# A change to a kernel

A Trainium2 kernel in raw Bass. Each change is traced through the code before it is run; then its result is given, and at the end why.

## The inputs

From the reference program:

~~~python
kernel_name = 'mk_adj_ffn_d1_adj_r2_e00a68'
~~~

The reference program's inputs, by name, type and shape:

~~~text
x: float32 [10000, 128]
adj: float32 [10000, 10000]
L0_gnn_item_feat: float32 [10000, 128]
L0_gnn_W_item: float32 [128, 128]
L0_gnn_b_item: float32 [128]
L0_gnn_W_user: float32 [128, 128]
L0_gnn_b_user: float32 [128]
L0_ffn_gate_w: float32 [128, 8]
L0_ffn_gate_b: float32 [8]
L0_ffn_w1: float32 [8, 128, 512]
L0_ffn_b1: float32 [8, 512]
L0_ffn_w2: float32 [8, 512, 128]
L0_ffn_b2: float32 [8, 128]
~~~

## The kernel

This version passes the check below. Parts that the changes do not touch are left out, as marked.

~~~python
import concourse.bass as bass
from concourse import mybir
from contextlib import ExitStack
P = 128
T = 10000
N = 10000
D = 128
E = 8
F = 512
FC = F // P
C = 1563
EPS = 1e-5
U = 500
NB = T // U
TP = 125
TJ = U // TP
KT = N // P
REST = N - KT * P
CT = 2
FULL = KT // CT
CHUNKS = FULL + 1
PER_ROW = 26
RAW = 10
SPLIT = 5
AHEAD = 2
ROWS = 112
BLOCKS = 14
CP = ROWS * BLOCKS
GROUPS = [4, 4, 3, 3]
GFIRST = [0, 4, 8, 11]
G = len(GROUPS)
LEAD = 2
DOWN_LAG = 2
STORE_LAG = 3
W = 132
MEAN, RSTD, PROB, TOKEN = 128, 129, 130, 131
NOWHERE = 1 << 20
IDENT, TRI, ONES, REV, EOFF, TOK0, CONST_W = 0, 128, 256, 384, 416, 448, 452
WIT, WUT, BITEM, ITREST, GATEW, GATEB, BUSER, B1, B2, WEIGHT_W = 0, 128, 256, 384, 400, 408, 440, 441, 473, 481
def build(nc, adj_main, adj_rest, x, item_t, const, weights, w1, w2, out):
    f32, f32r, i32 = mybir.dt.float32, mybir.dt.float32r, mybir.dt.int32
    ALU, ACT, AX = mybir.AluOpType, mybir.ActivationFunctionType, mybir.AxisListType.X
    slots = nc.dram_tensor("slots", (E * CP, W), f32, kind="Internal").ap()
    x_v = x.rearrange("(u p j) d -> u p j d", p=TP, j=TJ)
    out_v = out.rearrange("(u p j) d -> u p j d", p=TP, j=TJ)
    slots_v = slots.rearrange("(e p b) w -> e p b w", e=E, p=ROWS)
    slots_b = slots.rearrange("(e p b) w -> e b p w", e=E, p=ROWS)
    y_all = nc.dram_tensor("y_all", (E, P, CP), f32, kind="Internal").ap()
    def wait_alone(engine, semaphore, value):
        if type(value) is not int:
            engine.compute_val(value)
        engine.wait_ge(consts_in, 32)
        engine.wait_ge(semaphore, value)
    def stream(ctx, cst, wgt):
        def sb(name, shape, dt=f32):
            return ctx.enter_context(nc.sbuf_tensor(name, shape, dt))
        def pb(name, shape):
            return ctx.enter_context(nc.psum_tensor(name, shape, f32))
        def sem(name):
            return ctx.enter_context(nc.semaphore(name))
# ... lines 61 to 69 left out
        pay = sb("pay", [TP, TJ, W])
# ... lines 71 to 74 left out
        mv2 = sb("mv2", [TP, TJ, 2])
        std1 = sb("std1", [TP, TJ])
        std2 = sb("std2", [TP, TJ])
        rstd1 = sb("rstd1", [TP, TJ])
        xn1 = sb("xn1", [TP, TJ, D])
        xn2 = sb("xn2", [TP, TJ, D])
        xn1t = sb("xn1t", [P, U])
        xn2t = sb("xn2t", [P, U])
        rt = sb("rt", [P, U])
# ... lines 84 to 95 left out
        before = sb("before", [TP, TJ, E])
# ... lines 97 to 106 left out
        ps_x2 = pb("ps_x2", [P, U])
# ... lines 108 to 119 left out
        st2_ready, mv2_ready, std2_ready, rstd2_ready = sem("st2_ready"), sem("mv2_ready"), sem("std2_ready"), sem("rstd2_ready")
# ... lines 121 to 126 left out
        ROUTE_STEPS = 16
        ident = cst[:, IDENT:IDENT + P]
        def blocks(e, body):
            body(0, 0)
            body(1, 1)
            with e.Fori(1, NB // 2) as i:
                body(i * 2, 0)
                body(i * 2 + 1, 1)
        def tiles(c):
            return CT if c < FULL else 1
        def source(c):
            return raw[c % RAW][:] if c < FULL else raw_rest[:]
        block = ctx.enter_context(nc.Block())
        @block.sync
        def _(sp):
            sp.dma_start(cst[:], const).then_inc(consts_in, 16)
            sp.dma_start(wgt[:], weights).then_inc(consts_in, 16)
            def load_item(c):
                if c >= 4:
                    sp.wait_ge(h_made, c - 3)
                sp.dma_start(itm[c % 4][:], item_t[:, c * CT * P:(c + 1) * CT * P]).then_inc(itm_full[c % 4], 16)
            def body(u, par):
                first = type(u) is int and u == 0
                if not (type(u) is int and u < 2):
                    sp.wait_ge(x1_ready, u - 1)
                sp.dma_start(xin[par][:], x_v[u]).then_inc(x_full[par], 16)
                for c in range(FULL):
                    if first:
                        load_item(c)
                    if not (first and c < RAW):
                        sp.wait_ge(lo_ready, u * CHUNKS + (c - RAW + 1))
                    row, at = c * CT // PER_ROW, c * CT % PER_ROW
                    sp.dma_start(raw[c % RAW][:], adj_main[u, row, :, at * U:(at + CT) * U]).then_inc(raw_full[c % RAW], 16)
                    if c == 10:
                        if first:
                            sp.wait_ge(zeroed, 1)
                        else:
                            sp.wait_ge(lo_ready, u * CHUNKS)
                        sp.dma_start(raw_rest[0:REST, :], adj_rest[u, :, :]).then_inc(rest_full, 16)
                    if c == 6 and not (type(u) is int and u < 2):
                        store_x1(u - 2)
                    if first and c % 4 == 3 and c // 4 < E:
                        if c == 3:
                            sp.wait_ge(fill_set, 2)
                        sp.dma_start(slots_v[c // 4], fill[:].unsqueeze(1).to_broadcast([ROWS, BLOCKS, W])).then_inc(filled, 16)
            def store_x1(v):
                wait_alone(sp, most_ready, v + 1)
                sp.wait_ge(consts_in, 32)
                most = sp.value_load(most_i[0:1, 0:1])
                with sp.If(most > C):
                    sp.dma_start(out_v[v], pay[:, :, 0:D]).then_inc(x1_stored, 16)
                with sp.Else():
                    sp.sem_inc(x1_stored, 16)
            blocks(sp, body)
            sp.dma_start(w1r_0[:], w1[0]).then_inc(w_first, 16)
            sp.dma_start(w2r_0[:], w2[0].rearrange("(f p) d -> p f d", p=P)).then_inc(w_first, 16)
            store_x1(NB - 2)
            store_x1(NB - 1)
            sp.wait_ge(x1_stored, 16 * NB)
            sp.wait_ge(w_first, 32)
        @block.scalar
        def _(act):
            def h_high(c):
                act.wait_ge(h_made, c + 1)
                rows, n, at = (P, CT * D, c * CT * D) if c < FULL else (REST, D, KT * D)
                nc.scalar.activation(h_hi[0:rows, at:at + n], ps_h[c % 2][0:rows, 0:n], ACT.Copy).then_inc(hhi_ready, 1)
# ... lines 193 to 201 left out
            def relu(v, par):
                act.wait_ge(chunk_done, (v + 1) * CHUNKS)
                if not (type(v) is int and v == 0):
                    act.wait_ge(relu_turned, v)
                nc.scalar.activation(rt[:], acc[par][:], ACT.Relu, bias=wgt[:, BUSER:BUSER + 1]).then_inc(relu_ready, 1)
            def std_1(u):
                act.wait_ge(mv1_ready, u + 1)
                nc.scalar.activation(std1[:], mv1[:, :, 1], ACT.Sqrt, bias=eps[0:TP, :]).then_inc(std1_ready, 1)
            def std_2(v):
                act.wait_ge(mv2_ready, v + 1)
                nc.scalar.activation(std2[:], mv2[:, :, 1], ACT.Sqrt, bias=eps[0:TP, :]).then_inc(std2_ready, 1)
            def copy_xn1t(u):
                act.wait_ge(xn1_turned, u + 1)
                if not (type(u) is int and u == 0):
                    act.wait_ge(user_added, u)
                nc.scalar.activation(xn1t[:], ps_x1[:], ACT.Copy).then_inc(xn1t_ready, 1)
            def copy_xn2t(v):
                act.wait_ge(xn2_turned, v + 1)
                if not (type(v) is int and v == 0):
                    act.wait_ge(logits_made, v)
                nc.scalar.activation(xn2t[:], ps_x2[:], ACT.Copy).then_inc(xn2t_ready, 1)
            def exp_(v):
                act.wait_ge(shifted_ready, v + 1)
                nc.scalar.activation(ex[:], logit[:], ACT.Exp).then_inc(exp_ready, 1)
            def body(u, par):
                first = type(u) is int and u == 0
                for c in range(CHUNKS):
                    split_high(u, c)
                    if first and c + 1 < CHUNKS:
                        h_high(c + 1)
                    if c == 3 and not first:
                        relu(u - 1, 1 - par)
                    if c == 13:
                        std_1(u)
                        if not first:
                            std_2(u - 1)
                    if c == 23:
                        copy_xn1t(u)
                    if c == 20 and not first:
                        copy_xn2t(u - 1)
                    if c == 26 and not first:
                        exp_(u - 1)
# ... lines 244 to 252 left out
        def _(dve):
# ... lines 254 to 264 left out
            def h_low(c):
                dve.wait_ge(hhi_ready, c + 1)
                rows, n, at = (P, CT * D, c * CT * D) if c < FULL else (REST, D, KT * D)
                nc.vector.tensor_tensor(h_lo[0:rows, at:at + n], ps_h[c % 2][0:rows, 0:n],
                                        h_hi[0:rows, at:at + n].bitcast(f32), ALU.subtract).then_inc(hlo_ready, 1)
            def split_low(u, c):
                dve.wait_ge(hi_ready, u * CHUNKS + (c + 1))
                n = tiles(c) * U
                nc.vector.tensor_tensor(a_lo[c % SPLIT][:, 0:n], source(c), a_hi[c % SPLIT][:, 0:n].bitcast(f32),
                                        ALU.subtract).then_inc(lo_ready, 1)
# ... lines 275 to 283 left out
            def norm_1(u, par):
                dve.wait_ge(std1_ready, u + 1)
                nc.vector.reciprocal(rstd1[:], std1[:]).then_inc(rstd1_ready, 1)
                dve.wait_ge(rstd1_ready, u + 1)
                if not (type(u) is int and u == 0):
# ... lines 289 to 292 left out
                last.then_inc(xn1_ready, 1)
            def add_x1(v, par):
                dve.wait_ge(relu_turned, v + 1)
                if not (type(v) is int and v == 0):
                    dve.wait_ge(scattered, v * (16 * TJ))
                    dve.wait_ge(x1_stored, v * 16)
                nc.vector.tensor_tensor(pay[:, :, 0:D], ps_r[:], xin[par][:], ALU.add).then_inc(x1_ready, 1)
            def stats_2(v):
                dve.wait_ge(x1_ready, v + 1)
# ... lines 302 to 307 left out
                last.then_inc(mv2_ready, 1)
            def norm_2(v):
                dve.wait_ge(std2_ready, v + 1)
                nc.vector.tensor_copy(pay[:, :, MEAN], mv2[:, :, 0])
                nc.vector.reciprocal(pay[:, :, RSTD], std2[:]).then_inc(rstd2_ready, 1)
                dve.wait_ge(rstd2_ready, v + 1)
                if not (type(v) is int and v == 0):
                    dve.wait_ge(xn2_turned, v)
                for j in range(TJ):
                    last = nc.vector.tensor_scalar(xn2[:, j, :], pay[:, j, 0:D], mv2[:, j, 0:1], pay[:, j, RSTD:RSTD + 1],
                                                   ALU.subtract, ALU.mult)
                last.then_inc(xn2_ready, 1)
            def wide(a):
                return a.unsqueeze(2).to_broadcast([TP, TJ, E])
            steps = [0]
            def step(v, instruction):
                steps[0] += 1
                instruction.then_inc(route, 1)
                dve.wait_ge(route, v * ROUTE_STEPS + steps[0])
# ... lines 327 to 333 left out
            def softmax(v):
                dve.wait_ge(exp_ready, v + 1)
                step(v, nc.vector.reduce_sum(esum[:], ex[:], AX))
                step(v, nc.vector.reciprocal(rsum[:], esum[:]))
                step(v, nc.vector.tensor_tensor(prob[:], ex[:], wide(rsum[:]), ALU.mult))
                step(v, nc.vector.reduce_max(pay[:, :, PROB], prob[:], AX))
            def choose(v):
                step(v, nc.vector.tensor_tensor(cand[:], prob[:], wide(pay[:, :, PROB]), ALU.is_equal))
                step(v, nc.vector.tensor_tensor(cand[:], cand[:], cst[0:TP, REV:REV + TJ * E].rearrange("p (j e) -> p j e", e=E), ALU.mult))
                step(v, nc.vector.reduce_max(cmax[:], cand[:], AX))
            def count_rows(v):
                step(v, nc.vector.tensor_tensor(onehot[:], cand[:], wide(cmax[:]), ALU.is_equal))
                nc.vector.reduce_sum(rowsum[:], onehot[:].rearrange("p j e -> p e j"), AX).then_inc(rowsum_ready, 1)
            def place(v):
                dve.wait_ge(counts_made, v + 1)
                step(v, nc.vector.tensor_tensor(before[:, 0, :], ps_l[:, 32:32 + E], carry[:], ALU.add))
                for j in range(1, TJ):
                    step(v, nc.vector.tensor_tensor(before[:, j, :], before[:, j - 1, :], onehot[:, j - 1, :], ALU.add))
            def address(v):
                nc.vector.tensor_tensor(carry[:], carry[:], ps_l[:, 40:40 + E], ALU.add)
                nc.vector.tensor_scalar(over[:], before[:], float(C), float(NOWHERE), ALU.is_ge, ALU.mult)
                step(v, nc.vector.tensor_tensor(where[:], before[:], cst[0:TP, EOFF:EOFF + TJ * E].rearrange("p (j e) -> p j e", e=E), ALU.add))
                step(v, nc.vector.tensor_tensor(where[:], where[:], over[:], ALU.add))
# ... lines 357 to 367 left out
            def body(u, par):
                first = type(u) is int and u == 0
                for c in range(CHUNKS):
                    split_low(u, c)
                    if first and c + 1 < CHUNKS:
                        h_low(c + 1)
                    if c == 2:
                        stats_1(u, par)
                    if c == 17:
                        norm_1(u, par)
                    if not first:
                        if c == 8:
                            add_x1(u - 1, 1 - par)
                        if c == 10:
                            stats_2(u - 1)
                        if c == 15:
                            norm_2(u - 1)
                        if c == 24:
                            gate_shift(u - 1)
                        if c == 27:
                            softmax(u - 1)
                        if c == 28:
                            choose(u - 1)
                        if c == 29:
                            count_rows(u - 1)
                        if c == 32:
                            place(u - 1)
                        if c == 33:
                            address(u - 1)
                        if c == 34:
                            slots_of(u - 1)
# ... lines 399 to 411 left out
        def _(pe):
# ... lines 413 to 424 left out
            def products(u, par, c):
# ... lines 426 to 437 left out
                last.then_inc(chunk_done, 1)
            def user_part(u, par):
                pe.wait_ge(xn1t_ready, u + 1)
                nc.tensor.matmul(acc[par][:], wgt[:, WUT:WUT + D], xn1t[:], start=False, stop=False).then_inc(user_added, 1)
            def turn_xn1(u):
                pe.wait_ge(xn1_ready, u + 1)
                for j in range(TJ):
                    last = nc.tensor.transpose(ps_x1[:, j * TP:(j + 1) * TP], xn1[:, j, :], ident[0:TP, 0:TP])
                last.then_inc(xn1_turned, 1)
            def turn_relu(v):
                pe.wait_ge(relu_ready, v + 1)
                for j in range(TJ):
                    last = nc.tensor.transpose(ps_r[:, j, :], rt[:, j * TP:(j + 1) * TP], ident)
                last.then_inc(relu_turned, 1)
            def turn_xn2(v):
                pe.wait_ge(xn2_ready, v + 1)
                for j in range(TJ):
                    last = nc.tensor.transpose(ps_x2[:, j * TP:(j + 1) * TP], xn2[:, j, :], ident[0:TP, 0:TP])
                last.then_inc(xn2_turned, 1)
            def logits(v):
                pe.wait_ge(xn2t_ready, v + 1)
                for j in range(TJ):
                    last = nc.tensor.matmul(ps_l[:, j * E:(j + 1) * E], xn2t[:, j * TP:(j + 1) * TP], wgt[:, GATEW:GATEW + E],
                                            start=True, stop=True)
                last.then_inc(logits_made, 1)
            def count(v):
                pe.wait_ge(rowsum_ready, v + 1)
                nc.tensor.matmul(ps_l[:, 32:32 + E], cst[0:TP, TRI:TRI + TP], rowsum[:], start=True, stop=True)
                nc.tensor.matmul(ps_l[:, 40:40 + E], cst[0:TP, ONES:ONES + TP], rowsum[:], start=True, stop=True).then_inc(counts_made, 1)
            def body(u, par):
                first = type(u) is int and u == 0
                for c in range(CHUNKS):
                    if first and c + AHEAD < CHUNKS:
                        make_h(c + AHEAD)
                    products(u, par, c)
                    if c == 19:
                        turn_xn1(u)
                    if c == 26:
                        user_part(u, par)
                    if not first:
                        if c == 5:
                            turn_relu(u - 1)
                        if c == 17:
                            turn_xn2(u - 1)
                        if c == 21:
                            logits(u - 1)
                        if c == 30:
                            count(u - 1)
# ... lines 486 to 494 left out
        def _(pool):
            def scatter(v):
                wait_alone(pool, slots_ready, v + 1)
                for j in range(TJ):
                    nc.gpsimd.indirect_dma_start(slots, bass.IndirectOffsetOnAxis(ap=slot_i[:, j:j + 1], axis=0),
                                                 pay[:, j, :], None, bounds_check=E * CP - 1,
                                                 oob_is_err=False).then_inc(scattered, 16)
            pool.wait_ge(filled, 16 * E)
            with pool.Fori(0, NB) as v:
                scatter(v)
            pool.wait_ge(scattered, 16 * TJ * NB)
    def experts(ctx, cst, wgt):
        def sb(name, shape, dt=f32):
            return ctx.enter_context(nc.sbuf_tensor(name, shape, dt))
        def pb(name, shape):
            return ctx.enter_context(nc.psum_tensor(name, shape, f32))
        def sem(name):
            return ctx.enter_context(nc.semaphore(name))
        GC = max(GROUPS) * ROWS
# ... lines 514 to 516 left out
        w1l = [sb(f"w1l{i}", [P, F], f32r) for i in range(2)]
        w2h = [sb(f"w2h{i}", [P, FC, D], f32r) for i in range(2)]
        w2l = [sb(f"w2l{i}", [P, FC, D], f32r) for i in range(2)]
        natx = [sb(f"natx{i}", [ROWS, BLOCKS, W]) for i in range(2)]
        natr = [sb(f"natr{i}", [ROWS, BLOCKS, W]) for i in range(2)]
        xs = [sb(f"xs{i}", [ROWS, BLOCKS, D]) for i in range(2)]
        xh = [sb(f"xh{i}", [P, CP], f32r) for i in range(2)]
        xl = [sb(f"xl{i}", [P, CP], f32r) for i in range(2)]
        hr = [sb(f"hr{i}", [P, FC, GC]) for i in range(2)]
        hh = [sb(f"hh{i}", [P, FC, n * ROWS], f32r) for i, n in enumerate(GROUPS)]
        hl = [sb(f"hl{i}", [P, FC, n * ROWS], f32r) for i, n in enumerate(GROUPS)]
        yt = [sb(f"yt{i}", [P, GC]) for i in range(2)]
        shift = [sb(f"shift{i}", [ROWS, BLOCKS]) for i in range(2)]
        ysum = sb("ysum", [P, E * G])
        yzero = sb("yzero", [P, E * G])
        ybad = sb("ybad", [P, E * G])
        ybads = sb("ybads", [P, 1])
        res = [sb(f"res{i}", [ROWS, n, D]) for i, n in enumerate(GROUPS)]
        ps_1 = [pb(f"ps_1{i}", [P, GC]) for i in range(FC)]
        ps_x = pb("ps_x", [P, GC])
        ps_y = pb("ps_y", [P, GC])
        ps_o = [pb(f"ps_o{i}", [ROWS, 4, D]) for i in range(2)]
        w_full = [sem(f"w_full{i}") for i in range(2)]
        natx_full = [sem(f"natx_full{i}") for i in range(2)]
        natx_first = sem("natx_first")
        natr_full = [sem(f"natr_full{i}") for i in range(2)]
        whi_ready, wlo_ready, xs_ready, x_turned = sem("whi_ready"), sem("wlo_ready"), sem("xs_ready"), sem("x_turned")
        xh_ready, xl_ready, up_made, relu_done = sem("xh_ready"), sem("xl_ready"), sem("up_made"), sem("relu_done")
        hh_ready, hl_ready, down_made, yt_ready = sem("hh_ready"), sem("hl_ready"), sem("down_made"), sem("yt_ready")
        y_turned, res_ready, shift_ready = sem("y_turned"), sem("res_ready"), sem("shift_ready")
        y_stored = [sem(f"y_stored{i}") for i in range(2)]
        flagging, bad_counted = sem("flagging"), sem("bad_counted")
        written = [sem(f"written{i}") for i in range(G)]
        ident = cst[:, IDENT:IDENT + P]
        def each(e, body):
            body(0, 0)
            with e.Fori(0, (E - 2) // 2) as i:
                body(i * 2 + 1, 1)
                body(i * 2 + 2, 0)
            body(E - 1, 1)
        def at(n, least):
            return not (type(n) is int and n < least)
        def of(e, par):
            return (e // 2 + 1) * 16 if type(e) is int else (e + (2 - par)) * 8
        def cols(g):
            return GFIRST[g] * ROWS, GROUPS[g] * ROWS
        def ahead(e, q, g, lead, do):
            if g + lead < G:
                do(e, q, g + lead)
            elif not (type(e) is int and e == E - 1):
                do(e + 1, 1 - q, g + lead - G)
        def behind(e, q, g, lag, do):
            if g >= lag:
                do(e, q, g - lag)
            elif not (type(e) is int and e == 0):
                do(e - 1, 1 - q, g - lag + G)
        def finish(e, q, g, do):
            if type(e) is int and e == E - 1 and g > 0:
                if g == 1:
                    do(e - 1, 1 - q, G - 2)
                    do(e - 1, 1 - q, G - 1)
                else:
                    do(e, q, g - DOWN_LAG)
            else:
                behind(e, q, g, DOWN_LAG + 1, do)
        block = ctx.enter_context(nc.Block())
        @block.sync
        def _(sp):
            def load_w(e, q):
                if at(e, 2):
                    sp.wait_ge(wlo_ready, e - 1)
                sp.dma_start(w1r[q][:], w1[e]).then_inc(w_full[q], 16)
                sp.dma_start(w2r[q][:], w2[e].rearrange("(f p) d -> p f d", p=P)).then_inc(w_full[q], 16)
            def load_x(e, q):
                if at(e, 2):
                    sp.wait_ge(xs_ready, e * G - G)
                sp.dma_start(natx[q][:], slots_v[e]).then_inc(natx_full[q], 16)
            def load_r(e, q):
                if at(e, 2):
                    for g in range(G):
                        wait_alone(sp, written[g], (e - 1) * (16 * GROUPS[g]))
                sp.dma_start(natr[q][:], slots_v[e]).then_inc(natr_full[q], 16)
            def store_y(e, q, g):
                c0, n = cols(g)
                sp.wait_ge(yt_ready, e * G + (g + 1))
                sp.dma_start(y_all[e, :, c0:c0 + n], yt[g % 2][:, 0:n]).then_inc(y_stored[g % 2], 16)
            def body(e, q):
                if not (type(e) is int and e == E - 1):
                    load_x(e + 1, 1 - q)
                    load_w(e + 1, 1 - q)
                for g in range(G):
                    behind(e, q, g, STORE_LAG, store_y)
                    if g == 1:
                        load_r(e, q)
            sp.dma_start(natx[0][:, 0:GROUPS[0], :], slots_v[0, :, 0:GROUPS[0], :]).then_inc(natx_first, 16)
            sp.dma_start(natx[0][:, GROUPS[0]:, :], slots_v[0, :, GROUPS[0]:, :]).then_inc(natx_full[0], 16)
            each(sp, body)
            for g in range(G - STORE_LAG, G):
                store_y(E - 1, 1, g)
            for b in range(2):
                sp.wait_ge(y_stored[b], 16 * E * G // 2)
        @block.scalar
        def _(act):
            def w_high(e, q):
                if not (type(e) is int and e == 0):
                    act.wait_ge(w_full[q], of(e, q) * 2 - (1 - q) * 32)
                if at(e, 2):
                    act.wait_ge(down_made, e * G - G)
                nc.scalar.activation(w1h[q][:], w1r[q][:], ACT.Copy)
                nc.scalar.activation(w2h[q][:], w2r[q][:], ACT.Copy).then_inc(whi_ready, 1)
            def x_high(e, q, g):
                c0, n = cols(g)
                act.wait_ge(x_turned, e * G + (g + 1))
                if at(e, 2):
                    act.wait_ge(up_made, e * (G * FC) - G * FC)
                nc.scalar.activation(xh[q][:, c0:c0 + n], ps_x[:, 0:n], ACT.Copy).then_inc(xh_ready, 1)
            def relu(e, q, g):
                _, n = cols(g)
                if not (type(e) is int and e == 0 and g < 2):
                    act.wait_ge(hl_ready, e * G + (g - 1))
                for f in range(FC):
                    wait_alone(act, up_made, e * (G * FC) + (g * FC + f + 1))
                    nc.scalar.activation(hr[g % 2][:, f, 0:n], ps_1[f][:, 0:n], ACT.Relu,
                                         bias=b1_of(e, f)).then_inc(relu_done, 1)
            def y_out(e, q, g):
                _, n = cols(g)
                wait_alone(act, down_made, e * G + (g + 1))
                if not (type(e) is int and e == 0 and g < 2):
                    wait_alone(act, y_turned, e * G + (g - 1))
                    wait_alone(act, y_stored[g % 2], (e * 2 + g // 2) * 16)
                nc.scalar.activation(yt[g % 2][:, 0:n], ps_y[:, 0:n], ACT.Identity,
                                     bias=b2_of(e), accum_out=sum_of(e, g)).then_inc(yt_ready, 1)
            def b1_of(e, f):
                o = e * FC + (B1 + f)
                return wgt[:, o:o + 1] if type(e) is int else wgt[:, bass.ds(o, 1)]
            def sum_of(e, g):
                o = e * G + g
                return ysum[:, o:o + 1] if type(e) is int else ysum[:, bass.ds(o, 1)]
            def normalise(e, q, g):
                if type(e) is int and e == 0 and g < 2:
                    act.wait_ge(shift_ready, g + 1)
                if g == 0 and at(e, 1):
                    act.wait_ge(shift_ready, e + 2)
                    if at(e, 2):
                        act.wait_ge(x_turned, e * G - G)
                for k in range(GFIRST[g], GFIRST[g] + GROUPS[g]):
                    last = nc.scalar.activation(xs[q][:, k, :], natx[q][:, k, 0:D], ACT.Identity,
                                                scale=natx[q][:, k, RSTD:RSTD + 1], bias=shift[q][:, k:k + 1])
                last.then_inc(xs_ready, 1)
            def b2_of(e):
                o = e + B2
                return wgt[:, o:o + 1] if type(e) is int else wgt[:, bass.ds(o, 1)]
            def body(e, q):
                for g in range(G):
                    relu(e, q, g)
                    ahead(e, q, g, LEAD, x_high)
                    ahead(e, q, g, LEAD + 1, normalise)
                    behind(e, q, g, DOWN_LAG, y_out)
                    if g == 1 and not (type(e) is int and e == E - 1):
                        w_high(e + 1, 1 - q)
            w_high(0, 0)
            for g in range(LEAD):
                normalise(0, 0, g)
            for g in range(LEAD):
                x_high(0, 0, g)
            normalise(0, 0, LEAD)
            each(act, body)
            for g in range(G - DOWN_LAG, G):
                y_out(E - 1, 1, g)
        @block.vector
        def _(dve):
            def w_low(e, q):
                dve.wait_ge(whi_ready, e + 1)
                nc.vector.tensor_tensor(w1l[q][:], w1r[q][:], w1h[q][:].bitcast(f32), ALU.subtract)
                nc.vector.tensor_tensor(w2l[q][:], w2r[q][:], w2h[q][:].bitcast(f32), ALU.subtract).then_inc(wlo_ready, 1)
            def x_low(e, q, g):
                c0, n = cols(g)
                dve.wait_ge(xh_ready, e * G + (g + 1))
                nc.vector.tensor_tensor(xl[q][:, c0:c0 + n], ps_x[:, 0:n], xh[q][:, c0:c0 + n].bitcast(f32),
                                        ALU.subtract).then_inc(xl_ready, 1)
# ... lines 697 to 703 left out
                dve.wait_ge(hh_ready, e * G + (g + 1))
                nc.vector.tensor_tensor(hl[g][:], hr[b][:, :, 0:n], hh[g][:].bitcast(f32),
                                        ALU.subtract).then_inc(hl_ready, 1)
            def shifts(e, q):
                dve.wait_ge(natx_full[q], of(e, q))
                if at(e, 2):
                    dve.wait_ge(xs_ready, e * G - G)
                shifts_of(q, 0, BLOCKS)
            def shifts_of(q, b0, b1):
                nc.vector.scalar_tensor_tensor(out=shift[q][:, b0:b1], in0=natx[q][:, b0:b1, MEAN], scalar=-1.0,
                                               in1=natx[q][:, b0:b1, RSTD], op0=ALU.mult, op1=ALU.mult).then_inc(shift_ready, 1)
            def result(e, q, g):
                b = g % 2
                if g == 0:
                    dve.wait_ge(natr_full[q], of(e, q))
                dve.wait_ge(y_turned, e * G + (g + 1))
                if at(e, 1):
                    dve.wait_ge(written[g], e * (16 * GROUPS[g]))
                for k in range(GROUPS[g]):
                    row = natr[q][:, GFIRST[g] + k, :]
                    last = nc.vector.scalar_tensor_tensor(out=res[g][:, k, :], in0=ps_o[b][:, k, :], scalar=row[:, PROB:PROB + 1],
                                                          in1=row[:, 0:D], op0=ALU.mult, op1=ALU.add)
                last.then_inc(res_ready, 1)
            def body(e, q):
                others = not (type(e) is int and e == E - 1)
                for g in range(G):
                    ahead(e, q, g, LEAD, x_low)
                    if g == 0 and others:
                        shifts(e + 1, 1 - q)
                    if g == 2 and others:
                        w_low(e + 1, 1 - q)
                    soon = type(e) is int and e == E - 1 and g > 1
                    if soon:
                        finish(e, q, g, result)
                    split_h(e, g)
                    if not soon:
                        finish(e, q, g, result)
            w_low(0, 0)
            dve.wait_ge(natx_first, 16)
            shifts_of(0, 0, GROUPS[0])
            dve.wait_ge(natx_full[0], 16)
            shifts_of(0, GROUPS[0], BLOCKS)
            for g in range(LEAD):
                x_low(0, 0, g)
            each(dve, body)
            for g in range(G - DOWN_LAG, G):
                result(E - 1, 1, g)
            dve.wait_ge(yt_ready, E * G)
            nc.vector.tensor_scalar(yzero[:], ysum[:], 0.0, None, ALU.mult).then_inc(flagging, 1)
            dve.wait_ge(flagging, 1)
            nc.vector.tensor_scalar(ybad[:], yzero[:], 0.0, None, ALU.not_equal).then_inc(flagging, 1)
            dve.wait_ge(flagging, 2)
            nc.vector.reduce_sum(ybads[:], ybad[:], AX).then_inc(flagging, 1)
            dve.wait_ge(bad_counted, 1)
            nc.vector.tensor_copy(not_finite[:], ps_x[0:1, 0:1]).then_inc(flagging, 1)
        @block.tensor
        def _(pe):
            def turn_x(e, q, g):
                pe.wait_ge(xs_ready, e * G + (g + 1))
                if not (type(e) is int and e == 0 and g == 0):
                    pe.wait_ge(xl_ready, e * G + g)
                for k in range(GROUPS[g]):
                    last = nc.tensor.transpose(ps_x[:, k * ROWS:(k + 1) * ROWS], xs[q][:, GFIRST[g] + k, :],
                                               ident[0:ROWS, 0:ROWS])
                last.then_inc(x_turned, 1)
            def up(e, q, g):
                c0, n = cols(g)
                if g == 0:
                    pe.wait_ge(wlo_ready, e + 1)
                pe.wait_ge(xl_ready, e * G + (g + 1))
                for f in range(FC):
                    if not (type(e) is int and e == 0 and g == 0):
                        pe.wait_ge(relu_done, e * (G * FC) + ((g - 1) * FC + f + 1))
                    wh, wl = w1h[q][:, f * P:(f + 1) * P], w1l[q][:, f * P:(f + 1) * P]
                    o = ps_1[f][:, 0:n]
                    nc.tensor.matmul(o, wh, xh[q][:, c0:c0 + n], start=True, stop=False)
                    nc.tensor.matmul(o, wh, xl[q][:, c0:c0 + n], start=False, stop=False)
                    nc.tensor.matmul(o, wl, xh[q][:, c0:c0 + n], start=False, stop=True).then_inc(up_made, 1)
            def down(e, q, g):
                _, n = cols(g)
                pe.wait_ge(hl_ready, e * G + (g + 1))
                if not (type(e) is int and e == 0 and g == 0):
                    pe.wait_ge(yt_ready, e * G + g)
                for f in range(FC):
                    o = ps_y[:, 0:n]
                    hi, lo = hh[g][:, f, :], hl[g][:, f, :]
                    nc.tensor.matmul(o, w2h[q][:, f, :], hi, start=(f == 0), stop=False)
                    nc.tensor.matmul(o, w2h[q][:, f, :], lo, start=False, stop=False)
                    last = nc.tensor.matmul(o, w2l[q][:, f, :], hi, start=False, stop=(f == FC - 1))
                last.then_inc(down_made, 1)
            def turn_y(e, q, g):
                b = g % 2
                pe.wait_ge(yt_ready, e * G + (g + 1))
                if not (type(e) is int and e == 0 and g < 2):
                    pe.wait_ge(res_ready, e * G + (g - 1))
                for k in range(GROUPS[g]):
                    last = nc.tensor.transpose(ps_o[b][:, k, :], yt[b][:, k * ROWS:(k + 1) * ROWS], ident)
                last.then_inc(y_turned, 1)
            def body(e, q):
                for g in range(G):
                    up(e, q, g)
                    ahead(e, q, g, LEAD, turn_x)
                    behind(e, q, g, DOWN_LAG, down)
                    finish(e, q, g, turn_y)
            for g in range(LEAD):
                turn_x(0, 0, g)
            each(pe, body)
            for g in range(G - DOWN_LAG, G):
                down(E - 1, 1, g)
                turn_y(E - 1, 1, g)
            pe.wait_ge(flagging, 3)
            nc.tensor.matmul(ps_x[0:1, 0:1], ybads[:], cst[:, ONES:ONES + 1], start=True, stop=True).then_inc(bad_counted, 1)
        @block.gpsimd
        def _(pool):
            def write(e, q, g):
                wait_alone(pool, res_ready, e * G + (g + 1))
                for k in range(GROUPS[g]):
                    token = natr[q][:].bitcast(i32)[:, GFIRST[g] + k, TOKEN:TOKEN + 1]
                    nc.gpsimd.indirect_dma_start(out, bass.IndirectOffsetOnAxis(ap=token, axis=0), res[g][:, k, :], None,
                                                 bounds_check=T - 1, oob_is_err=False).then_inc(written[g], 16)
            def body(e, q):
                for g in range(G):
                    finish(e, q, g, write)
            each(pool, body)
            for g in range(G - DOWN_LAG, G):
                write(E - 1, 1, g)
            for g in range(G):
                pool.wait_ge(written[g], E * 16 * GROUPS[g])
    def guard(ctx, cst):
        def sb(name, shape, dt=f32):
            return ctx.enter_context(nc.sbuf_tensor(name, shape, dt))
        yb = sb("yb", [P, ROWS])
        row = sb("row", [ROWS, W])
# ... lines 837 to 842 left out
        ps = ctx.enter_context(nc.psum_tensor("ps", [ROWS, D], f32))
        loaded, turned, guarding, rewritten, block_free = [
            ctx.enter_context(nc.semaphore(n)) for n in ("loaded", "turned", "guarding", "rewritten", "block_free")]
        STEPS = 5
        def every(engine, body):
            flag = engine.value_load(not_finite[0:1, 0:1])
            with engine.If(flag > 0):
                with engine.Fori(0, E) as e:
                    with engine.Fori(0, BLOCKS) as b:
                        body(e, b, e * BLOCKS + (b + 1))
        block = ctx.enter_context(nc.Block())
        @block.sync
        def _(sp):
            def body(e, b, k):
                sp.wait_ge(block_free, k)
                sp.dma_start(yb[:], y_all[e, :, bass.ds(b * ROWS, ROWS)]).then_inc(loaded, 16)
                sp.dma_start(row[:], slots_b[e, b]).then_inc(loaded, 16)
            every(sp, body)
        @block.tensor
        def _(pe):
            def body(e, b, k):
                pe.wait_ge(loaded, k * 32)
                nc.tensor.transpose(ps[:], yb[:], cst[:, IDENT:IDENT + P]).then_inc(turned, 1)
            every(pe, body)
        @block.vector
        def _(dve):
            def body(e, b, k):
                def step(i, instruction):
                    instruction.then_inc(guarding, 1)
                    wait_alone(dve, guarding, k * STEPS + (i - STEPS))
                wait_alone(dve, turned, k)
                step(1, nc.vector.tensor_scalar(y[:], ps[:], row[:, PROB:PROB + 1], None, ALU.mult))
                nc.vector.tensor_scalar(above[:], y[:], 0.0, 1e4, ALU.is_gt, ALU.mult)
                nc.vector.tensor_scalar(below[:], y[:], 0.0, 1e4, ALU.is_lt, ALU.mult)
                step(2, nc.vector.tensor_tensor(less[:], y[:], y[:], ALU.subtract))
                nc.vector.tensor_scalar(finite[:], less[:], 0.0, None, ALU.is_equal)
                step(3, nc.vector.tensor_tensor(fixed[:], above[:], below[:], ALU.subtract))
                step(4, nc.vector.copy_predicated(fixed[:], finite[:], y[:]))
                step(5, nc.vector.tensor_tensor(fixed[:], fixed[:], row[:, 0:D], ALU.add))
            every(dve, body)
        @block.gpsimd
        def _(pool):
            pool.sem_inc(block_free, 1)
            def body(e, b, k):
                wait_alone(pool, guarding, k * STEPS)
                nc.gpsimd.indirect_dma_start(out, bass.IndirectOffsetOnAxis(ap=row[:].bitcast(i32)[:, TOKEN:TOKEN + 1], axis=0),
                                             fixed[:], None, bounds_check=T - 1, oob_is_err=False).then_inc(rewritten, 16)
                wait_alone(pool, rewritten, k * 16)
                pool.sem_inc(block_free, 1)
            every(pool, body)
    with ExitStack() as ctx:
        not_finite = ctx.enter_context(nc.sbuf_tensor("not_finite", [1, 1], i32))
        consts_in = ctx.enter_context(nc.semaphore("consts_in"))
        w1r_0 = ctx.enter_context(nc.sbuf_tensor("w1r0", [P, F], f32))
        w2r_0 = ctx.enter_context(nc.sbuf_tensor("w2r0", [P, FC, D], f32))
        w_first = ctx.enter_context(nc.semaphore("w_first"))
        cst = ctx.enter_context(nc.sbuf_tensor("cst", [P, CONST_W], f32))
        wgt = ctx.enter_context(nc.sbuf_tensor("wgt", [P, WEIGHT_W], f32))
# ... lines 901 to 906 left out
def kernel(x, adj, L0_gnn_item_feat, L0_gnn_W_item, L0_gnn_b_item, L0_gnn_W_user, L0_gnn_b_user,
# ... lines 908 to 923 left out
    const[:, REV:REV + TJ * E] = np.tile(np.arange(E, 0, -1), TJ)
    const[:, EOFF:EOFF + TJ * E] = np.tile(np.arange(E) * CP, TJ)
# ... lines 926 to 932 left out
    weights[:, GATEB:GATEB + TJ * E] = np.tile(np.asarray(L0_ffn_gate_b), TJ)
# ... lines 934 to 942 left out
    args = [nc.dram_tensor(k, v.shape, mybir.dt.from_np(v.dtype), kind="ExternalInput").ap() for k, v in arrays.items()]
    out = nc.dram_tensor("out", (T, D), mybir.dt.float32, kind="ExternalOutput").ap()
# ... lines 945 to 947 left out
~~~

## The check

Each version is built for the chip and then run in the instruction-level simulator with its race detector on. The run must end, and the outputs must be finite and agree with the reference within bounds. A version can fail by a data race, a semaphore race, a deadlock, NaN or inf, wrong values, a read of memory that it has not written, or a refusal by the build. The simulator fills memory that was never written with NaN and refuses most reads of bytes that still belong to an earlier tile. The race detector takes semaphore waits and drains, with what follows from them, as order. Queue order serves between TensorE's matmuls and transposes, except in the row-tile case below; on another engine it does not order a compute instruction's write after an earlier compute instruction's read, whatever the distance. It also counts as data races, when nothing orders them, two engines on one PSUM bank and 32-partition quadrant, reads included; two matmuls from different row tiles of one tiling mode into one bank and quadrant; and two Pool instructions in which different Q7 cores both read or both write the same 16 partitions, the cores being counted from each operand's start partition. A wait on an engine's compute instruction covers its earlier compute instructions. Most reads of SBUF or PSUM bytes last written under another tensor's name are refused, padding included.

## Change 1, to the kernel above

~~~diff
--- before.py
+++ after.py
@@ -32,8 +32,8 @@
 LEAD = 2
 DOWN_LAG = 2
 STORE_LAG = 3
-W = 132
-MEAN, RSTD, PROB, TOKEN = 128, 129, 130, 131
+PROB, TOKEN, XN, W = 128, 129, 130, 258
+NATS = 3
 NOWHERE = 1 << 20
 IDENT, TRI, ONES, REV, EOFF, TOK0, CONST_W = 0, 128, 256, 384, 416, 448, 452
 WIT, WUT, BITEM, ITREST, GATEW, GATEB, BUSER, B1, B2, WEIGHT_W = 0, 128, 256, 384, 400, 408, 440, 441, 473, 481
@@ -76,8 +76,8 @@
         std1 = sb("std1", [TP, TJ])
         std2 = sb("std2", [TP, TJ])
         rstd1 = sb("rstd1", [TP, TJ])
+        rstd2 = sb("rstd2", [TP, TJ])
         xn1 = sb("xn1", [TP, TJ, D])
-        xn2 = sb("xn2", [TP, TJ, D])
         xn1t = sb("xn1t", [P, U])
         xn2t = sb("xn2t", [P, U])
         rt = sb("rt", [P, U])
@@ -308,13 +308,12 @@
                 last.then_inc(mv2_ready, 1)
             def norm_2(v):
                 dve.wait_ge(std2_ready, v + 1)
-                nc.vector.tensor_copy(pay[:, :, MEAN], mv2[:, :, 0])
-                nc.vector.reciprocal(pay[:, :, RSTD], std2[:]).then_inc(rstd2_ready, 1)
+                nc.vector.reciprocal(rstd2[:], std2[:]).then_inc(rstd2_ready, 1)
                 dve.wait_ge(rstd2_ready, v + 1)
                 if not (type(v) is int and v == 0):
                     dve.wait_ge(xn2_turned, v)
                 for j in range(TJ):
-                    last = nc.vector.tensor_scalar(xn2[:, j, :], pay[:, j, 0:D], mv2[:, j, 0:1], pay[:, j, RSTD:RSTD + 1],
+                    last = nc.vector.tensor_scalar(pay[:, j, XN:W], pay[:, j, 0:D], mv2[:, j, 0:1], rstd2[:, j:j + 1],
                                                    ALU.subtract, ALU.mult)
                 last.then_inc(xn2_ready, 1)
             def wide(a):
@@ -452,7 +451,7 @@
             def turn_xn2(v):
                 pe.wait_ge(xn2_ready, v + 1)
                 for j in range(TJ):
-                    last = nc.tensor.transpose(ps_x2[:, j * TP:(j + 1) * TP], xn2[:, j, :], ident[0:TP, 0:TP])
+                    last = nc.tensor.transpose(ps_x2[:, j * TP:(j + 1) * TP], pay[:, j, XN:W], ident[0:TP, 0:TP])
                 last.then_inc(xn2_turned, 1)
             def logits(v):
                 pe.wait_ge(xn2t_ready, v + 1)
@@ -517,47 +516,41 @@
         w1l = [sb(f"w1l{i}", [P, F], f32r) for i in range(2)]
         w2h = [sb(f"w2h{i}", [P, FC, D], f32r) for i in range(2)]
         w2l = [sb(f"w2l{i}", [P, FC, D], f32r) for i in range(2)]
-        natx = [sb(f"natx{i}", [ROWS, BLOCKS, W]) for i in range(2)]
-        natr = [sb(f"natr{i}", [ROWS, BLOCKS, W]) for i in range(2)]
-        xs = [sb(f"xs{i}", [ROWS, BLOCKS, D]) for i in range(2)]
+        nat = [sb(f"nat{i}", [ROWS, BLOCKS, W]) for i in range(NATS)]
         xh = [sb(f"xh{i}", [P, CP], f32r) for i in range(2)]
         xl = [sb(f"xl{i}", [P, CP], f32r) for i in range(2)]
         hr = [sb(f"hr{i}", [P, FC, GC]) for i in range(2)]
         hh = [sb(f"hh{i}", [P, FC, n * ROWS], f32r) for i, n in enumerate(GROUPS)]
         hl = [sb(f"hl{i}", [P, FC, n * ROWS], f32r) for i, n in enumerate(GROUPS)]
         yt = [sb(f"yt{i}", [P, GC]) for i in range(2)]
-        shift = [sb(f"shift{i}", [ROWS, BLOCKS]) for i in range(2)]
         ysum = sb("ysum", [P, E * G])
         yzero = sb("yzero", [P, E * G])
         ybad = sb("ybad", [P, E * G])
         ybads = sb("ybads", [P, 1])
-        res = [sb(f"res{i}", [ROWS, n, D]) for i, n in enumerate(GROUPS)]
         ps_1 = [pb(f"ps_1{i}", [P, GC]) for i in range(FC)]
         ps_x = pb("ps_x", [P, GC])
         ps_y = pb("ps_y", [P, GC])
         ps_o = [pb(f"ps_o{i}", [ROWS, 4, D]) for i in range(2)]
         w_full = [sem(f"w_full{i}") for i in range(2)]
-        natx_full = [sem(f"natx_full{i}") for i in range(2)]
-        natx_first = sem("natx_first")
-        natr_full = [sem(f"natr_full{i}") for i in range(2)]
-        whi_ready, wlo_ready, xs_ready, x_turned = sem("whi_ready"), sem("wlo_ready"), sem("xs_ready"), sem("x_turned")
+        nat_full = [sem(f"nat_full{i}") for i in range(NATS)]
+        nat_first = sem("nat_first")
+        whi_ready, wlo_ready, x_turned = sem("whi_ready"), sem("wlo_ready"), sem("x_turned")
         xh_ready, xl_ready, up_made, relu_done = sem("xh_ready"), sem("xl_ready"), sem("up_made"), sem("relu_done")
         hh_ready, hl_ready, down_made, yt_ready = sem("hh_ready"), sem("hl_ready"), sem("down_made"), sem("yt_ready")
-        y_turned, res_ready, shift_ready = sem("y_turned"), sem("res_ready"), sem("shift_ready")
+        y_turned, res_ready = sem("y_turned"), sem("res_ready")
         y_stored = [sem(f"y_stored{i}") for i in range(2)]
         flagging, bad_counted = sem("flagging"), sem("bad_counted")
         written = [sem(f"written{i}") for i in range(G)]
         ident = cst[:, IDENT:IDENT + P]
         def each(e, body):
-            body(0, 0)
-            with e.Fori(0, (E - 2) // 2) as i:
-                body(i * 2 + 1, 1)
-                body(i * 2 + 2, 0)
-            body(E - 1, 1)
+            for n in range(E):
+                body(n, n % 2)
         def at(n, least):
             return not (type(n) is int and n < least)
         def of(e, par):
-            return (e // 2 + 1) * 16 if type(e) is int else (e + (2 - par)) * 8
+            return (e // 2 + 1) * 16
+        def landed(e):
+            return (e // NATS + 1) * 16
         def cols(g):
             return GFIRST[g] * ROWS, GROUPS[g] * ROWS
         def ahead(e, q, g, lead, do):
@@ -587,29 +580,23 @@
                     sp.wait_ge(wlo_ready, e - 1)
                 sp.dma_start(w1r[q][:], w1[e]).then_inc(w_full[q], 16)
                 sp.dma_start(w2r[q][:], w2[e].rearrange("(f p) d -> p f d", p=P)).then_inc(w_full[q], 16)
-            def load_x(e, q):
-                if at(e, 2):
-                    sp.wait_ge(xs_ready, e * G - G)
-                sp.dma_start(natx[q][:], slots_v[e]).then_inc(natx_full[q], 16)
-            def load_r(e, q):
-                if at(e, 2):
+            def load_x(e):
+                if at(e, NATS):
                     for g in range(G):
-                        wait_alone(sp, written[g], (e - 1) * (16 * GROUPS[g]))
-                sp.dma_start(natr[q][:], slots_v[e]).then_inc(natr_full[q], 16)
+                        sp.wait_ge(written[g], (e - NATS + 1) * (16 * GROUPS[g]))
+                sp.dma_start(nat[e % NATS][:], slots_v[e]).then_inc(nat_full[e % NATS], 16)
             def store_y(e, q, g):
                 c0, n = cols(g)
                 sp.wait_ge(yt_ready, e * G + (g + 1))
                 sp.dma_start(y_all[e, :, c0:c0 + n], yt[g % 2][:, 0:n]).then_inc(y_stored[g % 2], 16)
             def body(e, q):
                 if not (type(e) is int and e == E - 1):
-                    load_x(e + 1, 1 - q)
+                    load_x(e + 1)
                     load_w(e + 1, 1 - q)
                 for g in range(G):
                     behind(e, q, g, STORE_LAG, store_y)
-                    if g == 1:
-                        load_r(e, q)
-            sp.dma_start(natx[0][:, 0:GROUPS[0], :], slots_v[0, :, 0:GROUPS[0], :]).then_inc(natx_first, 16)
-            sp.dma_start(natx[0][:, GROUPS[0]:, :], slots_v[0, :, GROUPS[0]:, :]).then_inc(natx_full[0], 16)
+            sp.dma_start(nat[0][:, 0:GROUPS[0], :], slots_v[0, :, 0:GROUPS[0], :]).then_inc(nat_first, 16)
+            sp.dma_start(nat[0][:, GROUPS[0]:, :], slots_v[0, :, GROUPS[0]:, :]).then_inc(nat_full[0], 16)
             each(sp, body)
             for g in range(G - STORE_LAG, G):
                 store_y(E - 1, 1, g)
@@ -652,17 +639,6 @@
             def sum_of(e, g):
                 o = e * G + g
                 return ysum[:, o:o + 1] if type(e) is int else ysum[:, bass.ds(o, 1)]
-            def normalise(e, q, g):
-                if type(e) is int and e == 0 and g < 2:
-                    act.wait_ge(shift_ready, g + 1)
-                if g == 0 and at(e, 1):
-                    act.wait_ge(shift_ready, e + 2)
-                    if at(e, 2):
-                        act.wait_ge(x_turned, e * G - G)
-                for k in range(GFIRST[g], GFIRST[g] + GROUPS[g]):
-                    last = nc.scalar.activation(xs[q][:, k, :], natx[q][:, k, 0:D], ACT.Identity,
-                                                scale=natx[q][:, k, RSTD:RSTD + 1], bias=shift[q][:, k:k + 1])
-                last.then_inc(xs_ready, 1)
             def b2_of(e):
                 o = e + B2
                 return wgt[:, o:o + 1] if type(e) is int else wgt[:, bass.ds(o, 1)]
@@ -670,16 +646,12 @@
                 for g in range(G):
                     relu(e, q, g)
                     ahead(e, q, g, LEAD, x_high)
-                    ahead(e, q, g, LEAD + 1, normalise)
                     behind(e, q, g, DOWN_LAG, y_out)
                     if g == 1 and not (type(e) is int and e == E - 1):
                         w_high(e + 1, 1 - q)
             w_high(0, 0)
             for g in range(LEAD):
-                normalise(0, 0, g)
-            for g in range(LEAD):
                 x_high(0, 0, g)
-            normalise(0, 0, LEAD)
             each(act, body)
             for g in range(G - DOWN_LAG, G):
                 y_out(E - 1, 1, g)
@@ -704,32 +676,22 @@
                 dve.wait_ge(hh_ready, e * G + (g + 1))
                 nc.vector.tensor_tensor(hl[g][:], hr[b][:, :, 0:n], hh[g][:].bitcast(f32),
                                         ALU.subtract).then_inc(hl_ready, 1)
-            def shifts(e, q):
-                dve.wait_ge(natx_full[q], of(e, q))
-                if at(e, 2):
-                    dve.wait_ge(xs_ready, e * G - G)
-                shifts_of(q, 0, BLOCKS)
-            def shifts_of(q, b0, b1):
-                nc.vector.scalar_tensor_tensor(out=shift[q][:, b0:b1], in0=natx[q][:, b0:b1, MEAN], scalar=-1.0,
-                                               in1=natx[q][:, b0:b1, RSTD], op0=ALU.mult, op1=ALU.mult).then_inc(shift_ready, 1)
             def result(e, q, g):
                 b = g % 2
                 if g == 0:
-                    dve.wait_ge(natr_full[q], of(e, q))
+                    dve.wait_ge(nat_full[e % NATS], landed(e))
+                    if e == 0:
+                        dve.wait_ge(nat_first, 16)
                 dve.wait_ge(y_turned, e * G + (g + 1))
-                if at(e, 1):
-                    dve.wait_ge(written[g], e * (16 * GROUPS[g]))
                 for k in range(GROUPS[g]):
-                    row = natr[q][:, GFIRST[g] + k, :]
-                    last = nc.vector.scalar_tensor_tensor(out=res[g][:, k, :], in0=ps_o[b][:, k, :], scalar=row[:, PROB:PROB + 1],
+                    row = nat[e % NATS][:, GFIRST[g] + k, :]
+                    last = nc.vector.scalar_tensor_tensor(out=row[:, 0:D], in0=ps_o[b][:, k, :], scalar=row[:, PROB:PROB + 1],
                                                           in1=row[:, 0:D], op0=ALU.mult, op1=ALU.add)
                 last.then_inc(res_ready, 1)
             def body(e, q):
                 others = not (type(e) is int and e == E - 1)
                 for g in range(G):
                     ahead(e, q, g, LEAD, x_low)
-                    if g == 0 and others:
-                        shifts(e + 1, 1 - q)
                     if g == 2 and others:
                         w_low(e + 1, 1 - q)
                     soon = type(e) is int and e == E - 1 and g > 1
@@ -739,10 +701,6 @@
                     if not soon:
                         finish(e, q, g, result)
             w_low(0, 0)
-            dve.wait_ge(natx_first, 16)
-            shifts_of(0, 0, GROUPS[0])
-            dve.wait_ge(natx_full[0], 16)
-            shifts_of(0, GROUPS[0], BLOCKS)
             for g in range(LEAD):
                 x_low(0, 0, g)
             each(dve, body)
@@ -759,11 +717,13 @@
         @block.tensor
         def _(pe):
             def turn_x(e, q, g):
-                pe.wait_ge(xs_ready, e * G + (g + 1))
-                if not (type(e) is int and e == 0 and g == 0):
+                if e == 0 and g == 0:
+                    pe.wait_ge(nat_first, 16)
+                else:
+                    pe.wait_ge(nat_full[e % NATS], landed(e))
                     pe.wait_ge(xl_ready, e * G + g)
                 for k in range(GROUPS[g]):
-                    last = nc.tensor.transpose(ps_x[:, k * ROWS:(k + 1) * ROWS], xs[q][:, GFIRST[g] + k, :],
+                    last = nc.tensor.transpose(ps_x[:, k * ROWS:(k + 1) * ROWS], nat[e % NATS][:, GFIRST[g] + k, XN:W],
                                                ident[0:ROWS, 0:ROWS])
                 last.then_inc(x_turned, 1)
             def up(e, q, g):
@@ -818,8 +778,9 @@
             def write(e, q, g):
                 wait_alone(pool, res_ready, e * G + (g + 1))
                 for k in range(GROUPS[g]):
-                    token = natr[q][:].bitcast(i32)[:, GFIRST[g] + k, TOKEN:TOKEN + 1]
-                    nc.gpsimd.indirect_dma_start(out, bass.IndirectOffsetOnAxis(ap=token, axis=0), res[g][:, k, :], None,
+                    row = nat[e % NATS][:, GFIRST[g] + k, :]
+                    token = row.bitcast(i32)[:, TOKEN:TOKEN + 1]
+                    nc.gpsimd.indirect_dma_start(out, bass.IndirectOffsetOnAxis(ap=token, axis=0), row[:, 0:D], None,
                                                  bounds_check=T - 1, oob_is_err=False).then_inc(written[g], 16)
             def body(e, q):
                 for g in range(G):
~~~

### Trace

1. The hunks, in order.
- Constants: MEAN and RSTD go. PROB=128, TOKEN=129, XN=130, W=258, NATS=3. `slots`, `pay`, `fill` and the guard's `row` widen.
- Stream buffers: `rstd2` [125,4] is added and `xn2` is removed.
- `norm_2`: the reciprocal goes to `rstd2`, and the normalised rows go to `pay[:, j, XN:W]`.
- `turn_xn2`: reads `pay[:, j, XN:W]`.
- Experts: `nat` x3 replaces `natx`, `natr`, `xs`, `shift` and `res`. Semaphores `nat_full` x3 and `nat_first` replace the old ones. `each` is unrolled, and `landed` is new.
- SP: `load_x` waits on `written`; `load_r` is gone.
- ACT: `normalise` is gone.
- DVE: `shifts` is gone. `result` works in place in `nat` and loses its wait on `written`.
- PE: `turn_x` reads `nat[..., XN:W]`.
- Pool: `write` sends `row[:, 0:D]` from `nat`.

2. Space. Experts lose 14784+14784+14336+7168+112 = 51184 bytes per partition and gain 3·14·258·4 = 43344, so they shrink. The stream gains 2016 (pay), 16 (rstd2) and about 504 if `fill` has W columns, and loses 2048. The growth is small, so no sum is needed.

3. Is `pay[:, :, XN:W]` overwritten while scatter(v-1) still reads it? The write is in norm_2 at c==15. add_x1(v) at c==8 on the same engine has already waited `scattered, v * (16 * TJ)`, and PE's reads are covered by `xn2_turned, v`. For v=1 these are 64 and 1. Both readers are closed.

4. Does the scatter see XN? `slots_ready` is raised by DVE after norm_2, and a wait on an engine's compute instruction covers its earlier compute instructions. PROB is written by softmax. The TOKEN columns of `pay` and the contents of `fill` are set in lines left out, so they are not judged.

5. Operands. `rstd2[:, j:j+1]` is a [P,1] fp32 scalar written by the reciprocal and waited through `rstd2_ready`. The transposes take fp32 [112,128] slices of SBUF with unit step. `result` has one PSUM input and one SBUF input, and its output covers exactly the bytes of in1. All are legal.

6. Unrolling. `body(n, n % 2)` gives the same parities as before. `w_high` at e=1 waits 16·2=32; at e=2 it waits 32·2-32=32, the first pair of loads on `w_full[0]`, since expert 0 used `w_first`. At e=7 it waits 64·2=128, four pairs. The counts agree.

7. First use of `nat`. turn_x(0,0) reads blocks 0..3 after `nat_first` 16. turn_x(0,1) reads blocks 4..7 after `nat_full[0]` 16. `result(0,·,0)` waits for both loads. The first reads are covered.

8. Rows 0:D and XN:W of one block are disjoint, so DVE's in-place result does not meet a transpose. For group g of expert e, result also comes after `y_turned`, which follows that group's up and down.

9. Deadlock? SP enters body(2) with load_x(3), which needs write(0,0..3). write(0,3) follows result(0,3) at DVE body(1), g=2, after y_out(0,3), which needs `y_stored[1]` ≥ 16. That is store_y(0,1), at SP body(1), g=0. Everything required lies before SP's body(2). For e=7, load_x(7) at body(6) needs expert 4's writes, at the same distance. No cycle is found.

10. Now the waits that guard reuse of `nat`. load_x(3): `sp.wait_ge(written[g], (e - NATS + 1) * (16 * GROUPS[g]))` gives, for g=0, 1·16·4 = 64. The intended increments are the four DMAs of write(0,0). Which other increments can reach `written[0]` by then? Those of write(1,0), also four DMAs of 16.

11. Is write(1,0) held until write(0,0) has completed? Pool's only wait before it is `wait_alone(pool, res_ready, e * G + (g + 1))` = 5. res_ready 5 comes from result(1,0). Formerly result had `dve.wait_ge(written[g], e * (16 * GROUPS[g]))` = 64 before that, which closed the chain: increments 65..128 could not start before 64 had landed. The diff removes this wait. What is left in result(1,0) is `nat_full[1]` ≥ 16 and `y_turned` ≥ 5. load_x(1) and load_x(2) have no `written` wait. The y_turned chain goes through yt, ps_y, hl, xl and y_stored, none of which waits on `written`.

12. Could Pool queue order serve? The Trainium skill's DMA page ("Bandwidth & Descriptors") says that two DMAs in flight sharing one semaphore let a wait for the first pass on the second's early engine completions, and that nothing orders DMAs across the 16 engines. So `written[0]` ≥ 64 can be met by, for example, 60 from write(0,0) and 4 from write(1,0).

13. Are the two really concurrent with the wait? result(1,0) runs at DVE body(1), g=3. SP reaches load_x(3) after store_y(1,0), whose wait is yt_ready ≥ 5. Nothing orders write(1,0) after SP's wait. The same holds for g=1..3 and for later experts: load_x(4) waits 128 on `written[0]` while write(2,0) may be in flight.

14. Consequence for data: with such a mix, the wait on `written[0]` alone does not show that no DMA of write(0,0) still reads `row[:, 0:D]` of `nat[0]`. The ambiguity on the semaphore is at the wait itself. The final Pool wait, `E * 16 * GROUPS[g]`, is a full total and sound.

15. `nat_full`: load_x(3) raises `nat_full[0]` from 16 to 32 only after the `written` waits, which are meant to follow result(0,·). Apart from step 13's weakness, no mix arises there.

16. Weighing. Layout, counts, space and operands hold. The fault is the lost order between successive experts' scatters on `written[g]`, which load_x then waits on at intermediate values. It exists whatever the simulated timing, as no chain orders the increments. The forecast is a semaphore race on `written`, first at load_x(3).

Verdict before the run: it fails with a semaphore race (chance of passing: 10 in 100).

### Result

The version failed with a semaphore race.

~~~text
SemaphoreRace: Pool (I-7277) increments semaphore 182:written0 from 64 to 80 and is not ordered after SP (I-4623)'s wait for it >= 64, which can be met by Pool (I-7227) (incremented it to 16), Pool (I-7230) (incremented it to 32), Pool (I-7233) (incremented it to 48), Pool (I-7236) (incremented it to 64) and also by Pool (I-7230) (incremented it to 32), Pool (I-7233) (incremented it to 48), Pool (I-7236) (incremented it to 64) and this update: on hardware the wait may pass after either.
~~~

## Trying a fix

Steps 10 to 12 found it: SP's wait is load_x(3) on written[0] for 64, I-7227 to I-7236 are write(0,0), and the update from 64 to 80 opens write(1,0). Restoring result's wait orders every group's next scatters after the counted ones.

~~~diff
--- before.py
+++ after.py
@@ -684,4 +684,6 @@
                         dve.wait_ge(nat_first, 16)
                 dve.wait_ge(y_turned, e * G + (g + 1))
+                if at(e, 1):
+                    dve.wait_ge(written[g], e * (16 * GROUPS[g]))
                 for k in range(GROUPS[g]):
                     row = nat[e % NATS][:, GFIRST[g] + k, :]
~~~

For each group, result(e,q,g) now waits for all scatters of experts before e, and its res_ready releases the next ones, so SP's counts of 64, 128 and on can be met in one way only. No cycle appears, since those scatters need only earlier results, and no space is added. The risk left is a second fault behind this one, in left-out lines or in the order of accesses to nat; the printed chains seem to cover both. Chance of passing: 88 in 100.

The patched version passed the check.

The run confirms that the restored wait removes the race on `written` and brings no deadlock; it was not run on a chip. The patch cures the fault and keeps the three `nat` buffers and the in-place `result`. It gives up an overlap: DVE's `result(e, q, g)` again waits for group `g`'s scatters of expert `e - 1`, whose rows lie in another buffer. The same wait could stand in Pool's `write`, before its DMAs, instead of in `result`; that was not tried.

## Why change 1 failed

The deciding rule is that an increment which a `wait_ge` did not count, but which could help to meet it in place of a counted one, must be ordered after the wait, or after the increments that it counted. The message reports that the first half is missing, and the Trainium skill's DMA page, "DMA: Bandwidth & Descriptors", gives the hazard: a later DMA's early completions can fill the count. Before the change, the wait on `written[g]` in `result` gave the second half. On a chip the wait on `written[0]` alone could pass while a scatter still reads `row[:, 0:D]` (not run).

The trace in hindsight. The forecast was right. Steps 10 to 12 decided it, and they hold. Step 13 goes too far with "The same holds for g=1..3": it holds for groups 1 and 2, not for group 3. `y_out(1, 3)` waits for `y_stored[1]` ≥ 48, which needs `store_y(1, 1)`, and SP issues that in body(2) after `load_x(3)`'s waits. So `write(1, 3)` was already ordered after the wait on `written[3]`. In step 5 the slices that `turn_xn2` transposes are [125, 128], not [112, 128], and they are legal too. Recounted: 51184 against 43344 bytes, `w_full` 32, 32 and 128, the wait values 64 and 128. Step 4 left the TOKEN columns and `fill` open as left-out lines; the patched version does not touch them and passes, which settles them for the simulator. The pass also bears out step 9's freedom from deadlock, with the restored wait added. Step 14's mix on `written[0]` is ruled out in the patched version: the 64 on `written[0]` can come from the four DMAs of `write(0,0)` alone, and the other groups' waits are closed likewise.

To carry over. When a buffer merge removes a wait on a DMA semaphore, check whether that wait also kept successive users' increments apart, and whether any remaining intermediate wait on the semaphore can be met by the next user's DMAs.
